# A change to a kernel

A Trainium2 kernel in raw Bass. Each change is traced through the code before it is run; then its result is given, and at the end why.

## The inputs

From the reference program:

~~~python
kernel_name = 'mk_gps_d1_gnn_r8_8b9cd9'
~~~

The reference program's inputs, by name, type and shape:

~~~text
x: float32 [6250, 512]
src: int32 [100000]
dst: int32 [100000]
L0_gnn_W_self: float32 [512, 512]
L0_gnn_W_neigh: float32 [512, 512]
L0_gnn_bias: float32 [512]
L0_gnn_gamma: float32 [512]
L0_gnn_beta: float32 [512]
L0_mix_w_qkv: float32 [1536, 512]
L0_mix_w_out: float32 [512, 512]
L0_mix_b_out: float32 [512]
L0_ffn_gate_w: float32 [8, 512]
L0_ffn_gate_b: float32 [8]
L0_ffn_sw1: float32 [2, 256, 512]
L0_ffn_sb1: float32 [2, 256]
L0_ffn_sw2: float32 [2, 512, 256]
L0_ffn_sb2: float32 [2, 512]
L0_ffn_rw1: float32 [8, 256, 512]
L0_ffn_rb1: float32 [8, 256]
L0_ffn_rw2: float32 [8, 512, 256]
L0_ffn_rb2: float32 [8, 512]
~~~

## The kernel

This version passes the check below. Parts that the changes do not touch are left out, as marked.

~~~python
from contextlib import ExitStack
import concourse.bass as bass
from concourse import mybir
ALU = mybir.AluOpType
ACT = mybir.ActivationFunctionType
AX_X = mybir.AxisListType.X
F32 = mybir.dt.float32
F16 = mybir.dt.float16
I32 = mybir.dt.int32
U32 = mybir.dt.uint32
RMAX = bass.bass_isa.ReduceOp.max
N, D = 6250, 512
E_EDGES = 100000
T = 125
NT = N // T
G = 2
NG = NT // G
GT = G * T
KC = D // 128
SLOTS = 17
SPAN = SLOTS * 128
EPAD = E_EDGES + SPAN
EP, EC = 125, E_EDGES // 125
# ... lines 24 to 38 left out
def gps_layer_kernel(nc, x, edges, dst_flat, w_kv, w_q, w_sn, w_out, w_gate, w_1, w_2, b_1, b_2, rows, gate_b, out):
# ... lines 40 to 46 left out
    with ExitStack() as ctx:
        def sb(name, shape, dt):
            return ctx.enter_context(nc.sbuf_tensor(name, shape, dt))
        names = """
            dst_in kvq_in sn_in w1_in w2_in small_in rows_in wout_in
            consts iota_set ident_set
            mx_done mx_all mx_scale w_conv_hi w_conv_lo
            edge_cast edge_viol edge_cnt edge_sum edge_step sched_set
            x_in0 x_in1 ln_step ln_var ln_rs ln_out
            xn_hi xn_lo tab_out0 tab_out1 xt_ps xt_hi xt_lo xt_out
            k_ps k_neg v_ps k_exp k_relu v_sb kf ksum_add ctx_ps
# ... lines 58 to 66 left out
        sem = {n: ctx.enter_context(nc.semaphore(n)) for n in names}
# ... lines 68 to 82 left out
        ones = sb("ones", [128, 1], F32)
# ... lines 84 to 87 left out
        iota_f = sb("iota_f", [128, T], F32)
# ... lines 89 to 94 left out
        after = ohs[0:T, 0:2 * 3 * 2 * NT].bitcast(F32).rearrange("p (r n) -> p r n", r=3)
        row2 = ohs[0:T, 2 * 6 * NT:2 * 6 * NT + 2 * 64].bitcast(F32).rearrange("p (r n) -> p r n", r=4)
# ... lines 97 to 106 left out
        sched = sb("sched", [1, 2, 64], I32)
# ... lines 108 to 122 left out
        before = sb("before", [T, NE], F16)
# ... lines 124 to 129 left out
        wk = sb("wk", [T, NT, 2], F32)
        pos = sb("pos", [T, NT, 2], I32)
# ... lines 132 to 142 left out
        def carve(region, n, dt=F32, parts=128):
            words = n if dt == F32 else n // 2
            v = region[0:parts, at[0]:at[0] + words]
            at[0] += words
            assert at[0] <= region.shape[1]
            return v if dt == F32 else v.bitcast(dt)
# ... lines 149 to 158 left out
        tg = carve(region1, 2 * 2 * D, F16).rearrange("p (c n) -> p c n", c=2)
        tTc = carve(region1, 2 * KC * CH, F16).rearrange("p (s k n) -> p s k n", s=2, k=KC)
        gelc = carve(region1, 2 * CH).rearrange("p (c n) -> p c n", c=2)
        hTc = carve(region1, 2 * 2 * CH, F16).rearrange("p (s c n) -> p s c n", s=2, c=2)
        ysb = carve(region1, 2 * D).rearrange("p (c n) -> p c n", c=2)
        b2bc = carve(region1, NE * D).rearrange("p (e n) -> p e n", e=NE)
        region2 = sb("region2", [128, 11168], F32)
        at[0] = 0
        Wkv = carve(region2, 2 * KC * 2 * D, F16).rearrange("p (s k n) -> p s k n", s=2, k=KC)
        WoutT = carve(region2, KC * D).rearrange("p (k n) -> p k n", k=KC)
        ctxT = carve(region2, KC * 128).rearrange("p (k n) -> p k n", k=KC)
        Mf = carve(region2, KC * D).rearrange("p (k n) -> p k n", k=KC)
        cnt = carve(region2, 64)
# ... lines 172 to 182 stand in the diff
        qe = carve(region2, KC * GT).rearrange("p (k n) -> p k n", k=KC)
        hh = carve(region2, G * D)
        qr = hh[:, 0:KC * GT].rearrange("p (k n) -> p k n", k=KC)
        hh = hh[0:T, :].rearrange("p (j n) -> p j n", j=G)
        qh = carve(region2, 2 * KC * GT, F16).rearrange("p (s k n) -> p s k n", s=2, k=KC)
        mean = carve(region2, G * D, parts=T).rearrange("p (j n) -> p j n", j=G)
        tn = carve(region2, G * D, parts=T).rearrange("p (j n) -> p j n", j=G)
        tab2 = carve(region2, 2 * G * D, F16, T).rearrange("p (j n) -> p j n", j=G)
        tT = carve(region2, 2 * KC * GT, F16).rearrange("p (s k n) -> p s k n", s=2, k=KC)
        x2 = carve(region2, G * D, parts=T).rearrange("p (j n) -> p j n", j=G)
        mT = carve(region2, 2 * KC * GT, F16).rearrange("p (s k n) -> p s k n", s=2, k=KC)
        at[0] = 0
        tTd = [carve(region2, 2 * KC * GT, F16).rearrange("p (s k n) -> p s k n", s=2, k=KC) for _ in range(2)]
        geld = [carve(region2, 2 * GT).rearrange("p (c n) -> p c n", c=2) for _ in range(NS)]
        hTd = [carve(region2, 2 * 2 * GT, F16).rearrange("p (s c n) -> p s c n", s=2, c=2) for _ in range(NS)]
        acc = carve(region2, G * D, parts=T).rearrange("p (j n) -> p j n", j=G)
        yr = carve(region2, G * 2 * D, parts=T).rearrange("p (j k n) -> p j k n", j=G, k=2)
        res = carve(region2, G * D, parts=T).rearrange("p (j n) -> p j n", j=G)
        sb2 = carve(region2, 2 * D, parts=T).rearrange("p (j n) -> p j n", j=2)
        bank = [ctx.enter_context(nc.psum_tensor(f"bank{b}", [128, 512], F32)) for b in range(8)]
# ... lines 203 to 219 left out
        wlist = [(w_kv, region1[:, 0:2 * 2048], Wkv.rearrange("p s k n -> p s (k n)"), KVQ, "kvq_in"),
                 (w_q, region1[:, 2 * 2048:3 * 2048], Wq[:].rearrange("p s k n -> p s (k n)"), KVQ, "kvq_in"),
                 (w_sn, region2[:, 4096:8192], Wsn[:].rearrange("p s k n -> p s (k n)"), SN, "sn_in")]
# ... lines 223 to 225 left out
        wmm = nc.tensor.matmul
        def three(ps, xh, xl, wh, wl, first, last):
            wmm(ps, xh, wh, start=first, stop=False)
            wmm(ps, xh, wl, start=False, stop=False)
            return wmm(ps, xl, wh, start=False, stop=last)
        def past(i):
            return not isinstance(i, int) or i > 0
        def of(eng, value):
            return value if isinstance(value, int) else eng.to_reg(value)
        block = ctx.enter_context(nc.Block())
        @block.sync
        def _(sp):
            sp.dma_start(d_i[0:EP, :], dst_flat[0:E_EDGES].rearrange("(p c) -> p c", p=EP)).then_inc(sem["dst_in"], 16)
            sp.dma_start(n_i[0:EP, :], dst_flat[1:E_EDGES + 1].rearrange("(p c) -> p c", p=EP)).then_inc(sem["dst_in"], 16)
            sp.dma_start(wgf[:], w_gate).then_inc(sem["small_in"], 16)
            sp.dma_start(b1[:], b_1).then_inc(sem["small_in"], 16)
            sp.dma_start(gateb_bc[:], gate_b.partition_broadcast(128)).then_inc(sem["small_in"], 16)
            for r, t in enumerate((bias_bc, gamma_bc, beta_bc)):
# ... lines 244 to 250 stand in the diff
            sp.dma_start(WoutT, w_out.rearrange("p (k n) -> p k n", k=KC)).then_inc(sem["wout_in"], 16)
            sp.dma_start(Mf[0:T, 0, :], rows[3:4, :].partition_broadcast(T)).then_inc(sem["wout_in"], 16)
            def nodes(i):
                for j in range(G):
                    if past(i):
                        sp.wait_ge(sem["ln_out"], 2 * i + j - 1)
                    sp.dma_start(xa[j], x[bass.ds(i * GT + j * T, T), :]).then_inc(pair("x_in")[j], 16)
            nodes(0)
            with sp.Fori(1, NG) as i:
                nodes(i)
            def edge_steps(g, j):
                t = 2 * g + j
                first = sp.value_load(sched[0:1, 0, bass.ds(t, 1)], min_val=0, max_val=E_EDGES)
                lo = sp.value_load(sched[0:1, 1, bass.ds(t, 1)], min_val=0, max_val=4000)
                hi = sp.value_load(sched[0:1, 1, bass.ds(t + 1, 1)], min_val=1, max_val=4000)
                with sp.Fori(lo, hi) as r:
# ... lines 267 to 270 left out
                    off = nc.s_assert_within((first + (r - lo) * SPAN) * 2, 0, 2 * E_EDGES,
                                              skip_runtime_bounds_check_because="a tile has edges / SPAN steps, rounded up")
                    sp.dma_start(ebuf[j][:], edges[bass.ds(off, 2 * SPAN)].rearrange("(p q) -> p q", p=128)).then_inc(sem["e_in"], 16)
            sp.wait_ge(sem["sched_set"], 1)
# ... lines 275 to 279 left out
            def load_xt(i):
                if past(i):
                    sp.wait_ge(sem["h_ps"], 2 * i)
                sp.dma_start(xTg.rearrange("p s k n -> p (s k n)"), xnt[bass.ds(i, 1), :, :].rearrange("a p n -> (a p) n")).then_inc(sem["xt_in"], 16)
            def load_x(i):
                if past(i):
                    sp.wait_ge(sem["h_res"], 2 * i)
                sp.dma_start(xg, x[bass.ds(i * GT, GT), :].rearrange("(j p) n -> p j n", j=G)).then_inc(sem["xg_in"], 16)
            def store_x2(i):
                sp.wait_ge(sem["x2_sb"], 2 * i + 2)
                sp.dma_start(x2d[bass.ds(i * GT, GT), :].rearrange("(j p) n -> p j n", j=G), x2).then_inc(sem["x2_out"], 16)
            def store_normalised(i):
                sp.wait_ge(sem["tn_hi"], 2 * i + 2)
                sp.wait_ge(sem["tn_lo"], 2 * i + 2)
                sp.dma_start(table2[bass.ds(i * GT, GT), :].rearrange("(j p) n -> p j n", j=G), tab2).then_inc(sem["rows2_out"], 16)
                sp.wait_ge(sem["tt_sb"], 2 * i + 2)
                sp.dma_start(x2t[bass.ds(i, 1), :, :].rearrange("a p n -> (a p) n"), tT.rearrange("p s k n -> p (s k n)")).then_inc(sem["x2t_out"], 16)
# ... lines 297 to 311 left out
            with sp.Fori(1, NG - 1) as i:
# ... lines 313 to 315 left out
            sp.wait_ge(sem["agg_end"], NT)
# ... lines 317 to 320 left out
            for e in range(NE):
# ... lines 322 to 325 left out
                with sp.Fori(lo if e else 1, hi) as r:
# ... lines 327 to 329 left out
                    sp.dma_start(idx[:], slots[bass.ds(off, CH), :].rearrange("(p c) o -> p (c o)", p=128)).then_inc(sem["ix_in"], 16)
# ... lines 331 to 335 left out
            def load_turned(i, b, used=True):
                if used:
                    sp.wait_ge(sem["d_f1"], 2 * i - 2)
                sp.dma_start(tTd[b].rearrange("p s k n -> p (s k n)"), x2t[bass.ds(i, 1), :, :].rearrange("a p n -> (a p) n")).then_inc(pair("dt_in")[b], 16)
            def loads(i):
                if past(i):
                    sp.wait_ge(sem["d_res"], 2 * i)
                sp.dma_start(acc, x2d[bass.ds(i * GT, GT), :].rearrange("(j p) n -> p j n", j=G)).then_inc(sem["dx_in"], 16)
            def store(i):
                sp.wait_ge(sem["d_res"], 2 * i + 2)
                sp.dma_start(out[bass.ds(i * GT, GT), :].rearrange("(j p) n -> p j n", j=G), res).then_inc(sem["d_out"], 16)
# ... lines 347 to 349 left out
            with sp.Fori(0, (NG - 3) // 2) as m:
# ... lines 351 to 364 left out
        def _(pool):
# ... lines 366 to 386 left out
            def tabs(i):
# ... lines 388 to 390 left out
                for j in range(G):
                    pool.wait_ge(sem["xn_lo"], 2 * i + j + 1)
                    pool.dma_start(table[bass.ds(i * GT + j * T, T), :], tab[j]).then_inc(pair("tab_out")[j], 16)
# ... lines 394 to 398 left out
            def xt_store(i):
                for j in range(G):
                    pool.wait_ge(sem["xt_lo"], 2 * i + j + 1)
                pool.dma_start(xnt[bass.ds(i, 1), :, :].rearrange("a p n -> (a p) n"), xT.rearrange("p s k n -> p (s k n)")).then_inc(sem["xt_out"], 16)
# ... lines 403 to 407 left out
            with pool.Fori(0, NG - 1) as i:
# ... lines 409 to 417 left out
            def gathers(g, j):
                t = 2 * g + j
                lo = pool.value_load(sched[0:1, 1, bass.ds(t, 1)], min_val=0, max_val=4000)
                hi = pool.value_load(sched[0:1, 1, bass.ds(t + 1, 1)], min_val=1, max_val=4000)
                with pool.Fori(lo, hi) as r:
                    edges_in, rows_free = pool.to_reg((r + 1) * 16), pool.to_reg(r + 1)
                    pool.wait_ge(sem["consts"], 1)
                    pool.wait_ge(sem["e_in"], edges_in)
                    pool.wait_ge(sem["agg_half"], rows_free)
                    for s in range(SPLIT):
                        pool.indirect_dma_start(
                            out=ring[:, s, :], out_offset=None, in_=table,
                            in_offset=bass.IndirectOffsetOnAxis(ap=ebuf[j][:, 2 * s:2 * s + 1].bitcast(U32), axis=0),
                        ).then_inc(sem["gathered_a"], 16)
                    pool.wait_ge(sem["consts"], 1)
                    pool.wait_ge(sem["agg_ps"], rows_free)
                    for s in range(SPLIT, SLOTS):
                        pool.indirect_dma_start(
                            out=ring[:, s, :], out_offset=None, in_=table,
                            in_offset=bass.IndirectOffsetOnAxis(ap=ebuf[j][:, 2 * s:2 * s + 1].bitcast(U32), axis=0),
                        ).then_inc(sem["gathered_b"], 16)
            def dispatch(i):
                placed_in = of(pool, GATE_STEPS * i + 17)
                pool.wait_ge(sem["consts"], 1)
                pool.wait_ge(sem["gate_dve"], placed_in)
                for j in range(G):
                    for k in range(2):
                        pool.indirect_dma_start(
# ... lines 446 to 451 stand in the diff
            gathers(0, 1)
            pool.wait_ge(sem["slots_out"], 32)
            gathers(1, 0)
            gathers(1, 1)
            gathers(2, 0)
            gathers(2, 1)
            with pool.Fori(2, NG - 1) as i:
                gathers(i + 1, 0)
                dispatch(i - 2)
                gathers(i + 1, 1)
            dispatch(NG - 3)
            dispatch(NG - 2)
            dispatch(NG - 1)
            pool.wait_ge(sem["agg_end"], NT)
            pool.wait_ge(sem["rows2_out"], 16 * NG)
            def rows_of(r):
                rows_free = of(pool, 2 * r)
                pool.wait_ge(sem["consts"], 1)
                if past(r):
                    pool.wait_ge(sem["ct_ps"], rows_free)
                for c in range(2):
                    pool.indirect_dma_start(
                        out=tg[:, c, :], out_offset=None, in_=table2,
                        in_offset=bass.IndirectOffsetOnAxis(ap=idx[:, c:c + 1].bitcast(U32), axis=0),
# ... lines 476 to 480 left out
            with pool.Fori(1, total) as r:
                list_in = pool.to_reg((r + 1) * 16)
                pool.wait_ge(sem["consts"], 1)
# ... lines 484 to 487 left out
            pool.wait_ge(sem["consts"], 1)
# ... lines 489 to 491 left out
            def chosen_rows(i):
# ... lines 493 to 495 left out
                pool.tensor_copy(yi[:], pos[:, bass.ds(2 * i, 2), :].rearrange("p j k -> p (j k)")).then_inc(sem["yi_set"], 1)
                pool.tensor_copy(wcur[:], wk[:, bass.ds(2 * i, 2), :].rearrange("p j k -> p (j k)")).then_inc(sem["yi_set"], 1)
                slots_in = of(pool, 2 * i + 2)
                pool.wait_ge(sem["consts"], 1)
                pool.wait_ge(sem["yi_set"], slots_in)
                for j in range(G):
                    for k in range(2):
                        pool.indirect_dma_start(
                            out=yr[:, j, k, :], out_offset=None, in_=yd,
                            in_offset=bass.IndirectOffsetOnAxis(ap=yi[:, 2 * j + k:2 * j + k + 1].bitcast(U32), axis=0),
# ... lines 506 to 508 left out
            with pool.Fori(1, NG) as i:
                chosen_rows(i)
        @block.scalar
        def _(act):
# ... lines 513 to 525 left out
            def features(i):
                for j in range(G):
# ... lines 528 to 534 left out
                    act.activation(vf[j], bank[4 + j][0:T, :], ACT.Copy, scale=sv[0:T, S_KV:S_KV + 1]).then_inc(sem["v_sb"], 1)
# ... lines 536 to 548 left out
            with act.Fori(1, NG - 1) as i:
# ... lines 550 to 570 left out
            def gate(i):
# ... lines 572 to 574 left out
                for j in range(G):
                    act.activation(ge[:, j, :], gl[:, j, :], ACT.Exp, bias=gs[:, j, 0:1], accum_out=gs[:, j, 1:2]).then_inc(sem["gate_exp"], 1)
# ... lines 577 to 607 left out
            with act.Fori(2, NG) as i:
# ... lines 609 to 612 left out
            act.wait_ge(sem["agg_end"], NT)
# ... lines 614 to 632 left out
            def store_rows(n):
# ... lines 634 to 636 left out
                act.dma_start(yd[bass.ds(off, CH), :].rearrange("(p c) n -> p c n", p=128), ysb).then_inc(sem["y_st"], 16)
            turned_rows(0)
            for e in range(NE):
# ... lines 640 to 644 left out
                with act.Fori(lo + 1, hi) as r:
# ... lines 646 to 653 left out
                    for c in range(2):
                        f = 2 * e + c
                        act.activation(geld[e][:, c, :], two(e)[:, c, :], ACT.Gelu, bias=b1[:, f:f + 1],
                                       scale=sv[:, S_W1:S_W1 + 1]).then_inc(sem["d_gelu"], 1)
                    act.wait_ge(sem["d_gelu"], 4 * i + 2 * e + 2)
                    if past(i):
                        act.wait_ge(sem["d_f2"], 2 * i)
                    act.activation(hTd[e][:, 0], geld[e], ACT.Copy, scale=sg[:, HB:HB + 1]).then_inc(sem["d_hi"], 1)
            act.wait_ge(sem["x2_out"], 16 * NG)
            act.wait_ge(sem["rows2_out"], 16 * NG)
            act.wait_ge(sem["x2t_out"], 16 * NG)
            shared(0)
            with act.Fori(1, NG) as i:
# ... lines 667 to 676 stand in the diff
            pe.wait_ge(sem["w_conv_lo"], NW + 1)
            for name, start in (("ring_in", 1), ("agg_half", 1), ("agg_ps", 1), ("cp_ps", 1), ("y_sb", 3), ("y_st", 16)):
                pe.nop().then_inc(sem[name], start)
            def turn(i):
                for j in range(G):
                    pe.wait_ge(sem["ln_out"], 2 * i + j + 1)
                    if past(i):
                        pe.wait_ge(sem["xt_lo"], 2 * i + j - 1)
                    for k in range(KC):
                        last = pe.transpose(four(j)[:, k, :], xn[j][:, k * 128:(k + 1) * 128], ident[0:T, 0:T])
                    last.then_inc(sem["xt_ps"], 1)
            def keys_values(i):
                for j in range(G):
# ... lines 690 to 693 left out
                    for b, done, used in ((2, "k_ps", "k_relu"), (4, "v_ps", "v_sb")):
# ... lines 695 to 701 left out
            def context(i):
                for j in range(G):
                    pe.wait_ge(sem["kf"], 2 * i + j + 1)
                    pe.wait_ge(sem["v_sb"], 2 * i + j + 1)
                    for p in range(KC):
                        c = slice(128 * p, 128 * p + 128)
                        last = wmm(bank[6][:, c], vf[j][:, c], kf[j][:, c], start=False, stop=False, skip_group_check=True)
                    last.then_inc(sem["ctx_ps"], 1)
            turn(0)
            keys_values(0)
            turn(1)
            context(0)
            with pe.Fori(1, NG - 1) as i:
                keys_values(i)
                turn(i + 1)
# ... lines 717 to 722 stand in the diff
            last.then_inc(sem["ksum_ps"], 1)
            pe.wait_ge(sem["ctx_sb"], 1)
            pe.wait_ge(sem["wout_in"], 32)
            for p in range(KC):
                wmm(bank[p][:, :], ctxT[:, p, :], WoutT[:, p, :], start=True, stop=True).then_inc(sem["m_ps"], 1)
            def aggregate(g, j):
                t = 2 * g + j
                lo = pe.value_load(sched[0:1, 1, bass.ds(t, 1)], min_val=0, max_val=4000)
                hi = pe.value_load(sched[0:1, 1, bass.ds(t + 1, 1)], min_val=1, max_val=4000)
                if past(t):
                    pe.wait_ge(sem["mean_sb"], t)
                wmm(bank[6][0:T, :], zeros16[0:1, 0:T], zeros16[0:1, :], start=True, stop=False, skip_group_check=True)
                wmm(bank[7][0:T, 0:1], zeros16[0:1, 0:T], zeros16[0:1, 0:1], start=True, stop=False, skip_group_check=True)
                with pe.Fori(lo, hi) as r:
                    pe.wait_ge(sem["onehot_cnt"], r + 1)
                    wmm(bank[7][0:T, 0:1], ohc[:], ones16[:], start=False, stop=False, skip_group_check=True)
                    pe.wait_ge(sem["gathered_a"], (r + 1) * (16 * SPLIT))
                    for s in range(SLOTS):
                        if s == SPLIT:
                            pe.wait_ge(sem["gathered_b"], (r + 1) * (16 * (SLOTS - SPLIT)))
                        for part in range(2):
                            last = wmm(bank[6][0:T, :], oh[:, s, :], ring[:, s, part * D:(part + 1) * D],
# ... lines 745 to 750 left out
                wmm(bank[6][0:T, 0:1], zeros16[0:1, 0:T], zeros16[0:1, 0:1], start=False, stop=True, skip_group_check=True).then_inc(sem["agg_end"], 1)
# ... lines 752 to 768 left out
            def places(i):
                pe.wait_ge(sem["gate_dve"], GATE_STEPS * i + 9)
                for j in range(G):
                    ps = bank[3][0:T, 8 * j:8 + 8 * j]
                    wmm(ps, tri16[0:T, 0:T], chosen[:, j, :], start=True, stop=False)
                    if j:
                        wmm(ps, ones16w[0:T, 0:T], chosen[:, 0, :], start=False, stop=False)
                    last = wmm(ps, ones16w[0:T, 0:T], before[:], start=False, stop=True)
                last.then_inc(sem["pos_ps"], 1)
            def group(i, prev, nxt):
# ... lines 779 to 781 left out
                for c in range(KC):
                    for k in range(KC):
                        f = slice(128 * c, 128 * c + 128)
                        ps = two(4 + c // 2)[:, c % 2, :]
                        wmm(ps, Wq[:, 0, k, f], xTg[:, 0, k, :], start=(k == 0), stop=False)
                        wmm(ps, Wq[:, 0, k, f], xTg[:, 1, k, :], start=False, stop=False)
                        last = wmm(ps, Wq[:, 1, k, f], xTg[:, 0, k, :], start=False, stop=(k == KC - 1))
# ... lines 789 to 797 left out
                for j in range(G):
# ... lines 799 to 809 left out
                    if j == 0:
# ... lines 811 to 813 left out
                        for c in range(2):
                            pe.wait_ge(sem["q_u"], 4 * i + 2 * c + 2)
                            for k in range(2):
                                last = wmm(two(c)[:, k, :], blk[:], qe[:, 2 * c + k, :], start=True, stop=True)
                            last.then_inc(sem["den_ps"], 1)
                        if nxt is not None:
                            aggregate(nxt, 0)
                        if prev is not None:
                            pe.wait_ge(sem["mt_lo"], 2 * i + 2)
                            gate(prev)
                pe.wait_ge(sem["mh_done"], 1)
                pe.wait_ge(sem["q_hi"], 2 * i + 2)
                pe.wait_ge(sem["q_lo"], 2 * i + 2)
                for j in range(G):
                    for k in range(KC):
                        last = three(bank[j][0:T, :], qh[:, 0, k, both(j)], qh[:, 1, k, both(j)],
                                     Mh[:, 0, k, :], Mh[:, 1, k, :], k == 0, k == KC - 1)
                    last.then_inc(sem["att_ps"], 1)
                if prev is not None:
# ... lines 833 to 838 stand in the diff
            aggregate(0, 1)
            group(0, None, 1)
            group(1, 0, 2)
            with pe.Fori(2, NG - 1) as i:
                group(i, i - 1, i + 1)
            group(NG - 1, NG - 2, None)
            turn_normalised(NG - 1)
            pe.wait_ge(sem["gate_dve"], GATE_STEPS * (NG - 2) + 12)
            gate(NG - 1)
            places(NG - 1)
            pe.wait_ge(sem["gate_dve"], GATE_STEPS * NG)
            wmm(bank[2][0:T, 0:NE], ones16w[0:T, 0:T], before[:], start=True, stop=True).then_inc(sem["cnt_ps"], 1)
            pe.wait_ge(sem["sched2_set"], 1)
# ... lines 852 to 862 left out
            def hidden(e, r):
# ... lines 864 to 867 left out
                for c in range(2):
                    f = slice(256 * (NS + e) + 128 * c, 256 * (NS + e) + 128 * c + 128)
                    ps = bank[0][:, c * CH:(c + 1) * CH]
                    for k in range(KC):
                        wmm(ps, w1(0, k, f), tTc[:, 0, k, :], start=(k == 0), stop=False)
                        wmm(ps, w1(0, k, f), tTc[:, 1, k, :], start=False, stop=False)
                        last = wmm(ps, w1(1, k, f), tTc[:, 0, k, :], start=False, stop=(k == KC - 1))
# ... lines 875 to 887 left out
            for e in range(NE):
# ... lines 889 to 894 left out
                with pe.Fori(lo + 1, hi) as r:
# ... lines 896 to 899 left out
            def hidden_shared(i, b, e):
# ... lines 901 to 904 left out
                for c in range(2):
                    f = slice(256 * e + 128 * c, 256 * e + 128 * c + 128)
                    ps = two(e)[:, c, :]
                    for k in range(KC):
                        wmm(ps, w1(0, k, f), tTd[b][:, 0, k, :], start=(k == 0), stop=False)
                        wmm(ps, w1(0, k, f), tTd[b][:, 1, k, :], start=False, stop=False)
                        last = wmm(ps, w1(1, k, f), tTd[b][:, 0, k, :], start=False, stop=(k == KC - 1))
# ... lines 912 to 931 left out
            with pe.Fori(0, (NG - 1) // 2) as m:
# ... lines 933 to 938 left out
            project_shared(NG - 1, 1)
        @block.vector
        def _(dve):
            tt, ts, stt = dve.tensor_tensor, dve.tensor_scalar, dve.scalar_tensor_tensor
            for t, v in ((ones, 1.0), (ones16, 1.0), (half, -0.5), (zeros16, 0.0), (ones16w, 1.0), (mx, 0.0), (before, 0.0)):
                dve.memset(t[:], v).then_inc(sem["consts"], 1)
            dve.memset(no_nodes, 0).then_inc(sem["disp_set"], 1)
            dve.wait_ge(sem["ident_set"], 6)
            dve.tensor_copy(iota_f[:], iota_i[:]).then_inc(sem["iota_set"], 1)
            dve.wait_ge(sem["iota_set"], 1)
            dve.tensor_copy(iota_e[:], iota_f[:, 0:NE]).then_inc(sem["iota_set"], 1)
            dve.wait_ge(sem["iota_set"], 2)
            ts(eoff[:], iota_e[:], float(CAP), None, ALU.mult).then_inc(sem["disp_set"], 1)
# ... lines 952 to 958 stand in the diff
            dve.wait_ge(sem["edge_cast"], 2)
            dve.wait_ge(sem["iota_set"], 3)
            tt(junk[0:EP, :], d_i[0:EP, :], n_i[0:EP, :], ALU.is_gt).then_inc(sem["edge_viol"], 1)
# ... lines 962 to 1005 stand in the diff
            dve.wait_ge(sem["small_in"], 48)
            dve.tensor_reduce(mg[:, GW:GW + 1], wgf[:], AX_X, ALU.max, apply_absolute_value=True).then_inc(sem["mx_done"], 1)
            dve.tensor_reduce(mg[:, HB:HB + 1], b1[:], AX_X, ALU.max, apply_absolute_value=True).then_inc(sem["mx_done"], 1)
            dve.wait_ge(sem["mx_done"], NW + 2)
            n0 = 0
            for grp in (KVQ, SN, W1, W2):
                n1 = n0 + sum(w[3] == grp for w in wlist)
                r = dve.tensor_reduce(mg[:, grp:grp + 1], mx[:, n0:n1], AX_X, ALU.max)
                n0 = n1
                r.then_inc(sem["mx_done"], 1)
            dve.wait_ge(sem["mx_done"], NW + 6)
            dve.memset(mg[:, 7:8], 0.0).then_inc(sem["mx_all"], 1)
            dve.wait_ge(sem["mx_all"], 2)
            def scales(c0, c1, sm, n):
                ts(ma[:, c0:c1], ma[:, c0:c1], 2.0 ** -40, None, ALU.max).then_inc(sm, 1)
                dve.wait_ge(sm, n + 1)
                ts(mp[:, c0:c1].bitcast(I32), ma[:, c0:c1].bitcast(I32), 0x7F800000, None, ALU.bitwise_and).then_inc(sm, 1)
                dve.wait_ge(sm, n + 2)
                ts(sg[:, c0:c1].bitcast(I32), mp[:, c0:c1].bitcast(I32), -1.0, float((127 + 14 + 127) << 23), ALU.mult, ALU.add).then_inc(sm, 1)
                dve.wait_ge(sm, n + 3)
                ts(si[:, c0:c1].bitcast(I32), sg[:, c0:c1].bitcast(I32), -1.0, float(254 << 23), ALU.mult, ALU.add).then_inc(sm, 1)
# ... lines 1027 to 1030 left out
            for col, grp, f in ((S_KV, KVQ, 1 / XS), (S_Q, KVQ, 1 / (8 * XS)), (S_H, SN, 1 / XS), (S_W1, W1, 1 / XS), (S_G, GW, 1 / XS)):
                ts(sv[:, col:col + 1], si[:, grp:grp + 1], f, None, ALU.mult).then_inc(sem["mx_scale"], 1)
            tt(sv[:, S_W2:S_W2 + 1], si[:, W2:W2 + 1], si[:, HB:HB + 1], ALU.mult).then_inc(sem["mx_scale"], 1)
            for n, (_, held, dst, grp, _) in enumerate(wlist):
                dve.wait_ge(sem["w_conv_hi"], n + 1)
                stt(dst[:, 1, :], held, sg[:, grp:grp + 1], dst[:, 0, :], ALU.mult, ALU.subtract).then_inc(sem["w_conv_lo"], 1)
            dve.wait_ge(sem["w_conv_hi"], NW + 1)
            stt(Wg[:, 1].rearrange("p k n -> p (k n)"), wgf[:], sg[:, GW:GW + 1], Wg[:, 0].rearrange("p k n -> p (k n)"),
                ALU.mult, ALU.subtract).then_inc(sem["w_conv_lo"], 1)
            def statistics(i, src):
# ... lines 1041 to 1043 left out
                for j in range(G):
                    stats_in = of(dve, 4 * i + j + 1)
                    dve.wait_ge(sem["consts"], 1)
                    dve.wait_ge(sem["ln_step"], stats_in)
                    dve.bn_aggr(mv[:, j, :], st[:, j, :]).then_inc(sem["ln_step"], 1)
                for j in range(G):
                    dve.wait_ge(sem["ln_step"], 4 * i + 2 + j + 1)
                    ts(vs[:, j, :], mv[:, j, 1:2], EPS, XS ** -2, ALU.add, ALU.mult).then_inc(sem["ln_var"], 1)
            def normal(i, src, ready, done, f):
# ... lines 1053 to 1056 left out
                for j in range(G):
                    stats_in = of(dve, base + j + 1)
                    dve.wait_ge(sem["consts"], 1)
# ... lines 1060 to 1062 left out
                ts(vs[:], mv[:, :, 1:2], EPS, f, ALU.add, ALU.mult).then_inc(done, 1)
                dve.wait_ge(done, base + 5)
                ts(rs[:].bitcast(I32), vs[:].bitcast(I32), -0.5, float(0x5F3759DF), ALU.mult, ALU.add).then_inc(done, 1)
                for n in range(NEWTON):
# ... lines 1067 to 1069 left out
                    tt(y0[:, :, None], y0[:, :, None], vs[:], ALU.mult).then_inc(done, 1)
                    dve.wait_ge(done, base + 8 + 3 * n)
                    stt(rs[:], y0[:, :, None], 1.5, rs[:], ALU.add, ALU.mult).then_inc(done, 1)
            def rows_a(i):
                statistics(i, xa)
                for j in range(G):
# ... lines 1076 to 1078 left out
                    if past(i):
                        dve.wait_ge(sem["xt_ps"], 2 * i + j - 1)
                    ts(xn[j], xa[j], mv[:, j, 0:1], rs[:, j, :], ALU.subtract, ALU.mult).then_inc(sem["ln_out"], 1)
                for j in range(G):
                    dve.wait_ge(sem["xn_hi"], 2 * i + j + 1)
                    tt(tab[j][:, D:2 * D], xn[j], tab[j][:, 0:D], ALU.subtract).then_inc(sem["xn_lo"], 1)
            def keys(i):
                for j in range(G):
                    dve.wait_ge(sem["k_ps"], 2 * i + j + 1)
                    ts(ke[j], bank[2 + j][0:T, :], sv[0:T, S_KV:S_KV + 1], 0.0, ALU.mult, ALU.min).then_inc(sem["k_neg"], 1)
                for j in range(G):
                    dve.wait_ge(sem["k_relu"], 2 * i + j + 1)
                    dve.wait_ge(sem["k_exp"], 2 * i + j + 1)
# ... lines 1092 to 1108 stand in the diff
                hi = dve.value_load(sched[0:1, 1, bass.ds(t + 1, 1)], min_val=1, max_val=4000)
                value = of(dve, 3 + t)
                dve.wait_ge(sem["consts"], 1)
                dve.wait_ge(sem["iota_set"], value)
                with dve.Fori(lo, hi) as r:
                    dve.wait_ge(sem["e_in"], (r + 1) * 16)
                    dve.wait_ge(sem["agg_ps"], r + 1)
                    tt(oh, iota_f[:, None, :].broadcast_to([128, SLOTS, T]),
                       ebuf[j][:, 1:2 * SLOTS:2][:, :, None].broadcast_to([128, SLOTS, T]), ALU.is_equal).then_inc(sem["onehot"], 1)
                    dve.wait_ge(sem["onehot"], r + 1)
                    with nc.allow_low_precision("counts of at most 17 are whole numbers in float16"):
                        dve.tensor_reduce(ohc[:], oh.rearrange("p s n -> p n s"), AX_X, ALU.add).then_inc(sem["onehot_cnt"], 1)
                ts(iota_f[:], iota_f[:], float(T), None, ALU.add).then_inc(sem["iota_set"], 1)
            dve.wait_ge(sem["ctx_ps"], 2 * NG + 1)
            tt(ctxT, bank[6][:, :].rearrange("p (k n) -> p k n", k=KC), blk[:, None, :].broadcast_to([128, KC, 128]),
               ALU.mult).then_inc(sem["ctx_sb"], 1)
            dve.wait_ge(sem["wout_in"], 32)
            dve.wait_ge(sem["rows_in"], 48)
            tt(beta_bc[0:T, :], beta_bc[0:T, :], Mf[0:T, 0, :], ALU.add).then_inc(sem["beta_set"], 1)
            dve.wait_ge(sem["ksum_ps"], 1)
            ts(ksum[:], bank[7][:, 0:KC], 1e-30, None, ALU.max).then_inc(sem["ksum_sb"], 1)
            dve.wait_ge(sem["ksum_sb"], 1)
            dve.reciprocal(kinv[:], ksum[:]).then_inc(sem["kinv_set"], 1)
            dve.wait_ge(sem["kinv_set"], 1)
            dve.wait_ge(sem["beta_set"], 1)
            for p in range(KC):
                dve.wait_ge(sem["m_ps"], p + 1)
                ts(Mf[:, p, :], bank[p][:, :], kinv[:, p:p + 1], None, ALU.mult).then_inc(sem["mf_set"], 1)
            dve.wait_ge(sem["mf_set"], KC)
            dve.tensor_reduce(mg[:, MH:MH + 1], Mf.rearrange("p k n -> p (k n)"), AX_X, ALU.max,
# ... lines 1139 to 1144 stand in the diff
            ts(sv[:, S_ATT:S_ATT + 1], si[:, MH:MH + 1], 1 / QS, None, ALU.mult).then_inc(sem["mh_scale"], 1)
            dve.wait_ge(sem["mh_hi"], 1)
            stt(Mh[:, 1].rearrange("p k n -> p (k n)"), Mf.rearrange("p k n -> p (k n)"), sg[:, MH:MH + 1],
                Mh[:, 0].rearrange("p k n -> p (k n)"), ALU.mult, ALU.subtract).then_inc(sem["mh_done"], 1)
            dve.wait_ge(sem["mh_done"], 1)
            def means(g, j):
                dve.wait_ge(sem["agg_end"], 2 * g + j + 1)
                ts(dg[:, j, 0:1], bank[7][0:T, 0:1], 1.0, None, ALU.max).then_inc(sem["deg_step"], 1)
                dve.wait_ge(sem["deg_step"], 4 * g + 2 * j + 1)
                dve.reciprocal(dg[:, j, 1:2], dg[:, j, 0:1]).then_inc(sem["deg_step"], 1)
                dve.wait_ge(sem["deg_step"], 4 * g + 2 * j + 2)
                if past(g):
                    dve.wait_ge(sem["mt_ps"], 2 * g)
                ts(mean[:, j, :], bank[6][0:T, :], dg[:, j, 1:2], None, ALU.mult).then_inc(sem["mean_sb"], 1)
            def split_normalised(i):
                for j in range(G):
                    dve.wait_ge(sem["tn_hi"], 2 * i + j + 1)
                    tt(tab2[:, j, D:2 * D], tn[:, j, :], tab2[:, j, 0:D], ALU.subtract).then_inc(sem["tn_lo"], 1)
            def gate(i):
# ... lines 1164 to 1168 left out
                dve.wait_ge(sem["consts"], 1)
# ... lines 1170 to 1173 left out
                dve.wait_ge(sem["consts"], 1)
# ... lines 1175 to 1177 left out
                ts(gs[:, :, 0:1], g8[:, :, 0:1], -1.0, None, ALU.mult).then_inc(done, 1)
# ... lines 1179 to 1181 left out
                tt(choice[:], iota_e[0:T, None, None, :].broadcast_to([T, G, 2, NE]),
                   gif[:, :, :, None].broadcast_to([T, G, 2, NE]), ALU.is_equal).then_inc(done, 1)
                dve.wait_ge(done, base + 8)
                tt(chosen[:], choice[:, :, 0, :], choice[:, :, 1, :], ALU.add).then_inc(done, 1)
# ... lines 1186 to 1188 left out
                tt(wk[:, bass.ds(2 * i, 2), :], ew[:], gs[:, :, 2:3].broadcast_to([T, G, 2]), ALU.mult).then_inc(done, 1)
            def places(i):
                done, base = sem["gate_dve"], GATE_STEPS * i
                dve.wait_ge(sem["pos_ps"], i + 1)
                tt(place[:], bank[3][0:T, 0:16].rearrange("p (j e) -> p j e", j=G),
                   eoff[0:T, None, :].broadcast_to([T, G, NE]), ALU.add).then_inc(done, 1)
                dve.wait_ge(done, base + 12)
                tt(placed[:], choice[:], place[:, :, None, :].broadcast_to([T, G, 2, NE]), ALU.mult).then_inc(done, 1)
# ... lines 1197 to 1202 left out
                dve.tensor_copy(pos[:, bass.ds(2 * i, 2), :], posf[:]).then_inc(done, 1)
                ts(tok[:], tok[:], GT, None, ALU.add).then_inc(done, 1)
                tt(before[:], before[:], chosen[:, 0, :], ALU.add).then_inc(done, 1)
                dve.wait_ge(done, base + 18)
                tt(before[:], before[:], chosen[:, 1, :], ALU.add).then_inc(done, 1)
                assert GATE_STEPS == 19
            def group(i, prev, nxt):
                for c in range(2):
# ... lines 1211 to 1215 left out
                    ts(qe[:, cc, :], two(4 + c), sv[:, S_Q:S_Q + 1], 0.0, ALU.mult, ALU.min).then_inc(sem["q_neg"], 1)
                for j in range(G):
                    dve.wait_ge(sem["mt_hi"], 2 * i + j + 1)
                    tt(mT[:, 1, :, both(j)], four(2 + j), mT[:, 0, :, both(j)], ALU.subtract).then_inc(sem["mt_lo"], 1)
                for c in range(2):
# ... lines 1221 to 1223 left out
                    tt(qe[:, cc, :], qe[:, cc, :], qr[:, cc, :], ALU.add).then_inc(sem["q_phi"], 1)
# ... lines 1225 to 1228 left out
                for c in range(2):
                    cc = slice(2 * c, 2 * c + 2)
                    dve.wait_ge(sem["den_ps"], 2 * i + c + 1)
                    ts(qr[:, cc, :], two(c), 1e-8, None, ALU.add).then_inc(sem["q_den"], 1)
# ... lines 1233 to 1236 left out
                for c in range(2):
                    cc = slice(2 * c, 2 * c + 2)
                    dve.wait_ge(sem["q_hi"], 2 * i + c + 1)
                    tt(qh[:, 1, cc, :], qe[:, cc, :], qh[:, 0, cc, :], ALU.subtract).then_inc(sem["q_lo"], 1)
# ... lines 1241 to 1247 left out
                tt(xg, xg, beta_bc[0:T, None, :].broadcast_to([T, G, D]), ALU.add).then_inc(sem["xb"], 1)
# ... lines 1249 to 1252 left out
                for j in range(G):
                    stt(hh[:, j, :], hh[:, j, :], mv[:, j, 0:1], gamma_bc[0:T, :], ALU.subtract, ALU.mult).then_inc(sem["h_gam"], 1)
# ... lines 1255 to 1267 left out
                for j in range(G):
                    if past(i):
                        dve.wait_ge(sem["tn_lo"], 2 * i)
                    ts(tn[:, j, :], x2[:, j, :], mv[:, j, 0:1], rs[:, j, :], ALU.subtract, ALU.mult).then_inc(sem["tn_sb"], 1)
# ... lines 1272 to 1280 left out
            with dve.Fori(2, NG - 1) as i:
# ... lines 1282 to 1286 left out
            CN, KA, KB, SH = (row2[:, r, :] for r in range(4))
            P0, P1, P2 = (after[:, r, :] for r in range(3))
            stepped = sem["cnt_step"]
            dve.wait_ge(sem["agg_end"], NT)
            dve.wait_ge(sem["cnt_ps"], 1)
            ts(CN[:, 0:NE], bank[2][0:T, 0:NE], CH - 1.0, 1.0 / CH, ALU.add, ALU.mult).then_inc(stepped, 1)
            dve.memset(KA, 0.0).then_inc(stepped, 1)
            dve.memset(KB, 0.0).then_inc(stepped, 1)
            dve.wait_ge(stepped, 3)
            ts(sched2[:, 0:NE], CN[:, 0:NE], -0.5 + 0.5 / CH, 2.0, ALU.add, ALU.max).then_inc(stepped, 1)
# ... lines 1297 to 1299 left out
            dve.tensor_copy(KA[:, 1:NE + 1], sched2[:, 0:NE]).then_inc(stepped, 1)
            ts(SH[:, 0:NE], sched2[:, 0:NE], float(CH), -float(CAP), ALU.mult, ALU.add).then_inc(stepped, 1)
            dve.tensor_copy(P2, P0).then_inc(stepped, 1)
            n = 8
            for e in range(1, NE):
                dve.wait_ge(stepped, n)
                ts(P1, P0, float(e * CAP), SH[:, e - 1:e], ALU.is_ge, ALU.mult).then_inc(stepped, 1)
                dve.wait_ge(stepped, n + 1)
                tt(P2, P2, P1, ALU.add).then_inc(stepped, 1)
                n += 2
            a, b, d = KA, KB, 1
            while d < NE + 1:
                dve.wait_ge(stepped, n)
                dve.tensor_copy(b[:, 0:d], a[:, 0:d]).then_inc(stepped, 1)
                tt(b[:, d:NE + 1], a[:, d:NE + 1], a[:, 0:NE + 1 - d], ALU.add).then_inc(stepped, 1)
# ... lines 1315 to 1318 left out
            dve.wait_ge(sem["agg_end"], NT)
# ... lines 1320 to 1331 left out
            def low(r):
                dve.wait_ge(sem["c_hi"], r + 1)
                stt(hTc[:, 1], gelc, sg[:, HB:HB + 1], hTc[:, 0], ALU.mult, ALU.subtract).then_inc(sem["c_lo"], 1)
            turned_rows(0)
            for e in range(NE):
# ... lines 1337 to 1342 left out
                with dve.Fori(lo + 1, hi) as r:
# ... lines 1344 to 1348 left out
            tt(sb2[:, 0, :], sb2[:, 0, :], sb2[:, 1, :], ALU.add).then_inc(sem["sb2_sum"], 1)
            dve.wait_ge(sem["sb2_sum"], 1)
            def combine(i):
                for e in range(NS):
                    dve.wait_ge(sem["d_hi"], 2 * i + e + 1)
                    stt(hTd[e][:, 1], geld[e], sg[:, HB:HB + 1], hTd[e][:, 0], ALU.mult, ALU.subtract).then_inc(sem["d_lo"], 1)
                dve.wait_ge(sem["dx_in"], 16 * (i + 1))
                tt(acc, acc, sb2[:, 0:1, :].broadcast_to([T, G, D]), ALU.add).then_inc(sem["sb2_sum"], 1)
# ... lines 1357 to 1370 left out
            with dve.Fori(1, NG) as i:
# ... lines 1372 to 1374 left out
def kernel(**inputs):
# ... lines 1376 to 1382 left out
    src = np.concatenate([a["src"], np.zeros(SPAN, np.int32)]).astype(np.int32)
    dst = np.concatenate([a["dst"], np.full(SPAN, N, np.int32)]).astype(np.int32)
# ... lines 1385 to 1411 left out
~~~

## The check

Each version is built for the chip and then run in the instruction-level simulator with its race detector on. The run must end, and the outputs must be finite and agree with the reference within bounds. A version can fail by a data race, a semaphore race, a deadlock, NaN or inf, wrong values, a read of memory that it has not written, or a refusal by the build. The simulator fills memory that was never written with NaN and refuses most reads of bytes that still belong to an earlier tile. The race detector takes semaphore waits and drains, with what follows from them, as order. Queue order serves between TensorE's matmuls and transposes, except in the row-tile case below; on another engine it does not order a compute instruction's write after an earlier compute instruction's read, whatever the distance. It also counts as data races, when nothing orders them, two engines on one PSUM bank and 32-partition quadrant, reads included; two matmuls from different row tiles of one tiling mode into one bank and quadrant; and two Pool instructions in which different Q7 cores both read or both write the same 16 partitions, the cores being counted from each operand's start partition. A wait on an engine's compute instruction covers its earlier compute instructions. Most reads of SBUF or PSUM bytes last written under another tensor's name are refused, padding included.

## Change 1, to the kernel above

~~~diff
--- before.py
+++ after.py
@@ -172,11 +172,11 @@
         thr = carve(region2, 64)
         row = carve(region2, 8 * 64, parts=1).rearrange("p (r n) -> p r n", r=8)
         tri = carve(region2, 128)
+        d_f = carve(region2, EC)
+        junk = carve(region2, EC)
         at[0] = 0
         d_i = carve(region2, EC).bitcast(I32)
         n_i = carve(region2, EC).bitcast(I32)
-        d_f = carve(region2, EC)
-        junk = carve(region2, EC)
         at[0] = 0
         xg = carve(region2, G * D, parts=T).rearrange("p (j n) -> p j n", j=G)
         xTg = carve(region2, 2 * KC * GT, F16).rearrange("p (s k n) -> p s k n", s=2, k=KC)
@@ -244,7 +244,6 @@
                 sp.dma_start(t[:], rows[r:r + 1, :].partition_broadcast(128)).then_inc(sem["rows_in"], 16)
             for src, held, _, _, loaded in wlist:
                 sp.dma_start(held, src).then_inc(sem[loaded], 16)
-            sp.wait_ge(sem["edge_cnt"], NT - 1)
             sp.wait_ge(sem["edge_viol"], 2)
             sp.wait_ge(sem["w_conv_hi"], NW + 1)
             sp.wait_ge(sem["w_conv_lo"], NW + 1)
@@ -446,6 +445,7 @@
                             out=slots, out_offset=bass.IndirectOffsetOnAxis(ap=posi[:, j, k:k + 1].bitcast(U32), axis=0),
                             in_=tok[:, j:j + 1], in_offset=None,
                         ).then_inc(sem["scat"], 16)
+            pool.wait_ge(sem["sched_set"], 1)
             gathers(0, 0)
             pool.wait_ge(sem["mf_max"], 1)
             pool.partition_all_reduce(ma[:, 6:7], mg[:, 6:7], 128, RMAX).then_inc(sem["mh_all"], 1)
@@ -667,10 +667,7 @@
                 shared(i)
         @block.tensor
         def _(pe):
-            pe.wait_ge(sem["edge_cnt"], NT - 1)
-            pe.wait_ge(sem["edge_viol"], 2)
-            pe.wait_ge(sem["consts"], 7)
-            wmm(bank[7][0:1, 0:52], ones[0:EP, :], cnt[0:EP, 0:52], start=True, stop=True).then_inc(sem["edge_sum"], 1)
+            pe.wait_ge(sem["consts"], 8)
             pe.wait_ge(sem["ident_set"], 6)
             wmm(bank[6][:, :], zeros16[0:1, 0:128], zeros16[0:1, :], start=True, stop=False, skip_group_check=True).then_inc(sem["ctx_ps"], 1)
             pe.wait_ge(sem["w_conv_hi"], NW + 1)
@@ -717,6 +714,9 @@
                 context(i)
             keys_values(NG - 1)
             context(NG - 1)
+            pe.wait_ge(sem["edge_cnt"], NT)
+            pe.wait_ge(sem["v_sb"], 2 * NG)
+            wmm(bank[5][0:1, 0:52], ones[0:EP, :], cnt[0:EP, 0:52], start=True, stop=True).then_inc(sem["edge_sum"], 1)
             pe.wait_ge(sem["ksum_add"], 2 * NG + 1)
             for p in range(KC):
                 last = wmm(bank[7][:, p:p + 1], kacc[:, 128 * p:128 * p + 128], ones[0:T, :], start=(p == 0), stop=True, skip_group_check=True)
@@ -833,6 +833,7 @@
                     places(prev)
                 if nxt is not None:
                     aggregate(nxt, 1)
+            pe.wait_ge(sem["sched_set"], 1)
             pe.wait_ge(sem["ksum_sb"], 1)
             pe.wait_ge(sem["mf_set"], KC)
             aggregate(0, 0)
@@ -952,7 +953,7 @@
             dve.wait_ge(sem["ident_set"], 9)
             dve.tensor_copy(ident16[:], ident[:]).then_inc(sem["disp_set"], 1)
             dve.tensor_copy(tri16[:], tri[:]).then_inc(sem["disp_set"], 1)
-            ts(thr[:, 0:NT], iota_f[:, 0:NT], float(T), None, ALU.mult).then_inc(sem["iota_set"], 1)
+            ts(thr[:, 0:NT + 1], iota_f[:, 0:NT + 1], float(T), None, ALU.mult).then_inc(sem["iota_set"], 1)
             dve.wait_ge(sem["dst_in"], 32)
             dve.tensor_copy(d_f[0:EP, :], d_i[0:EP, :]).then_inc(sem["edge_cast"], 1)
             dve.memset(cnt[0:EP, :], 0.0).then_inc(sem["edge_cast"], 1)
@@ -962,44 +963,6 @@
             dve.wait_ge(sem["edge_viol"], 1)
             dve.tensor_reduce(cnt[0:EP, 51:52], junk[0:EP, :], AX_X, ALU.add).then_inc(sem["edge_viol"], 1)
             dve.wait_ge(sem["edge_viol"], 2)
-            ts(junk[0:EP, :], d_f[0:EP, :], thr[0:EP, 1:2], 0.0, ALU.is_lt, ALU.add,
-               accum_out=cnt[0:EP, 1:2]).then_inc(sem["edge_cnt"], 1)
-            with dve.Fori(2, NT) as t:
-                dve.wait_ge(sem["edge_cnt"], t - 1)
-                ts(junk[0:EP, :], d_f[0:EP, :], thr[0:EP, bass.ds(t, 1)], 0.0, ALU.is_lt, ALU.add,
-                   accum_out=cnt[0:EP, bass.ds(t, 1)]).then_inc(sem["edge_cnt"], 1)
-            dve.wait_ge(sem["edge_sum"], 1)
-            CS, ST, EN, KA, KB, U = (row[:, r, :] for r in range(6))
-            dve.tensor_copy(CS[:, 0:52], bank[7][0:1, 0:52]).then_inc(sem["edge_step"], 1)
-            dve.memset(KA[:], 0.0).then_inc(sem["edge_step"], 1)
-            dve.memset(KB[:], 0.0).then_inc(sem["edge_step"], 1)
-            dve.wait_ge(sem["edge_step"], 3)
-            dve.memset(CS[:, NT:NT + 1], float(E_EDGES)).then_inc(sem["edge_step"], 1)
-            ts(U[:, 0:1], CS[:, 51:52], 1.0, None, ALU.min).then_inc(sem["edge_step"], 1)
-            dve.wait_ge(sem["edge_step"], 5)
-            ts(U[:, 1:2], U[:, 0:1], -1.0, 1.0, ALU.mult, ALU.add).then_inc(sem["edge_step"], 1)
-            ts(U[:, 2:3], U[:, 0:1], float(E_EDGES), None, ALU.mult).then_inc(sem["edge_step"], 1)
-            dve.wait_ge(sem["edge_step"], 7)
-            ts(ST[:, 0:NT], CS[:, 0:NT], U[:, 1:2], None, ALU.mult).then_inc(sem["edge_step"], 1)
-            ts(EN[:, 0:NT], CS[:, 1:NT + 1], U[:, 1:2], U[:, 2:3], ALU.mult, ALU.add).then_inc(sem["edge_step"], 1)
-            dve.wait_ge(sem["edge_step"], 9)
-            tt(EN[:, 0:NT], EN[:, 0:NT], ST[:, 0:NT], ALU.subtract).then_inc(sem["edge_step"], 1)
-            dve.wait_ge(sem["edge_step"], 10)
-            ts(EN[:, 0:NT], EN[:, 0:NT], SPAN - 1.0, 1.0 / SPAN, ALU.add, ALU.mult).then_inc(sem["edge_step"], 1)
-            dve.wait_ge(sem["edge_step"], 11)
-            ts(sched[:, 1, 0:NT], EN[:, 0:NT], -0.5 + 1.0 / 8192, 1.0, ALU.add, ALU.max).then_inc(sem["edge_step"], 1)
-            dve.wait_ge(sem["edge_step"], 12)
-            dve.tensor_copy(KA[:, 1:NT + 1], sched[:, 1, 0:NT]).then_inc(sem["edge_step"], 1)
-            a, b, d, n = KA, KB, 1, 13
-            while d < NT + 1:
-                dve.wait_ge(sem["edge_step"], n)
-                dve.tensor_copy(b[:, 0:d], a[:, 0:d]).then_inc(sem["edge_step"], 1)
-                tt(b[:, d:NT + 1], a[:, d:NT + 1], a[:, 0:NT + 1 - d], ALU.add).then_inc(sem["edge_step"], 1)
-                a, b, d, n = b, a, 2 * d, n + 2
-            dve.wait_ge(sem["edge_step"], n)
-            dve.tensor_copy(sched[:, 1, 0:NT + 1], a[:, 0:NT + 1]).then_inc(sem["edge_step"], 1)
-            dve.wait_ge(sem["edge_step"], n + 1)
-            dve.tensor_copy(sched[:, 0, 0:NT], ST[:, 0:NT]).then_inc(sem["sched_set"], 1)
             for n, (_, held, _, grp, loaded) in enumerate(wlist):
                 dve.wait_ge(sem[loaded], 16 * sum(w[3] == grp for w in wlist))
                 dve.tensor_reduce(mx[:, n:n + 1], held, AX_X, ALU.max, apply_absolute_value=True).then_inc(sem["mx_done"], 1)
@@ -1092,17 +1055,57 @@
                     dve.wait_ge(sem["ctx_ps"], 2 * i + 1)
                     dve.wait_ge(sem["ksum_add"], 2 * i + 1)
                     tt(kf[j], ke[j], kr[j], ALU.add).then_inc(sem["kf"], 1)
+            def counts(i):
+                for j in range(G):
+                    if past(2 * i + j):
+                        dve.wait_ge(sem["edge_cnt"], 2 * i + j)
+                    ts(junk[0:EP, :], d_f[0:EP, :], thr[0:EP, bass.ds(2 * i + j + 1, 1)], 0.0, ALU.is_lt, ALU.add,
+                       accum_out=cnt[0:EP, bass.ds(2 * i + j + 1, 1)]).then_inc(sem["edge_cnt"], 1)
             def lo_t(i):
                 for j in range(G):
                     dve.wait_ge(sem["xt_hi"], 2 * i + j + 1)
                     tt(xT[:, 1, :, both(j)], four(j), xT[:, 0, :, both(j)], ALU.subtract).then_inc(sem["xt_lo"], 1)
             rows_a(0)
             lo_t(0)
+            counts(0)
             with dve.Fori(0, NG - 1) as i:
                 rows_a(i + 1)
                 keys(i)
                 lo_t(i + 1)
+                counts(i + 1)
             keys(NG - 1)
+            dve.wait_ge(sem["edge_sum"], 1)
+            CS, ST, EN, KA, KB, U = (row[:, r, :] for r in range(6))
+            dve.tensor_copy(CS[:, 0:52], bank[5][0:1, 0:52]).then_inc(sem["edge_step"], 1)
+            dve.memset(KA[:], 0.0).then_inc(sem["edge_step"], 1)
+            dve.memset(KB[:], 0.0).then_inc(sem["edge_step"], 1)
+            dve.wait_ge(sem["edge_step"], 3)
+            dve.memset(CS[:, NT:NT + 1], float(E_EDGES)).then_inc(sem["edge_step"], 1)
+            ts(U[:, 0:1], CS[:, 51:52], 1.0, None, ALU.min).then_inc(sem["edge_step"], 1)
+            dve.wait_ge(sem["edge_step"], 5)
+            ts(U[:, 1:2], U[:, 0:1], -1.0, 1.0, ALU.mult, ALU.add).then_inc(sem["edge_step"], 1)
+            ts(U[:, 2:3], U[:, 0:1], float(E_EDGES), None, ALU.mult).then_inc(sem["edge_step"], 1)
+            dve.wait_ge(sem["edge_step"], 7)
+            ts(ST[:, 0:NT], CS[:, 0:NT], U[:, 1:2], None, ALU.mult).then_inc(sem["edge_step"], 1)
+            ts(EN[:, 0:NT], CS[:, 1:NT + 1], U[:, 1:2], U[:, 2:3], ALU.mult, ALU.add).then_inc(sem["edge_step"], 1)
+            dve.wait_ge(sem["edge_step"], 9)
+            tt(EN[:, 0:NT], EN[:, 0:NT], ST[:, 0:NT], ALU.subtract).then_inc(sem["edge_step"], 1)
+            dve.wait_ge(sem["edge_step"], 10)
+            ts(EN[:, 0:NT], EN[:, 0:NT], SPAN - 1.0, 1.0 / SPAN, ALU.add, ALU.mult).then_inc(sem["edge_step"], 1)
+            dve.wait_ge(sem["edge_step"], 11)
+            ts(sched[:, 1, 0:NT], EN[:, 0:NT], -0.5 + 1.0 / 8192, 1.0, ALU.add, ALU.max).then_inc(sem["edge_step"], 1)
+            dve.wait_ge(sem["edge_step"], 12)
+            dve.tensor_copy(KA[:, 1:NT + 1], sched[:, 1, 0:NT]).then_inc(sem["edge_step"], 1)
+            a, b, d, n = KA, KB, 1, 13
+            while d < NT + 1:
+                dve.wait_ge(sem["edge_step"], n)
+                dve.tensor_copy(b[:, 0:d], a[:, 0:d]).then_inc(sem["edge_step"], 1)
+                tt(b[:, d:NT + 1], a[:, d:NT + 1], a[:, 0:NT + 1 - d], ALU.add).then_inc(sem["edge_step"], 1)
+                a, b, d, n = b, a, 2 * d, n + 2
+            dve.wait_ge(sem["edge_step"], n)
+            dve.tensor_copy(sched[:, 1, 0:NT + 1], a[:, 0:NT + 1]).then_inc(sem["edge_step"], 1)
+            dve.wait_ge(sem["edge_step"], n + 1)
+            dve.tensor_copy(sched[:, 0, 0:NT], ST[:, 0:NT]).then_inc(sem["sched_set"], 1)
             def onehots(g, j):
                 t = 2 * g + j
                 lo = dve.value_load(sched[0:1, 1, bass.ds(t, 1)], min_val=0, max_val=4000)
@@ -1139,6 +1142,7 @@
                               apply_absolute_value=True).then_inc(sem["mf_max"], 1)
             dve.wait_ge(sem["disp_set"], 4)
             dve.wait_ge(sem["slots_out"], 32)
+            dve.wait_ge(sem["sched_set"], 1)
             onehots(0, 0)
             dve.wait_ge(sem["mh_all"], 1)
             scales(MH, MH + 1, sem["mh_scale"], 0)
~~~

### Trace

1. Hunks in order.
 - Carve: `d_f` and `junk` move from behind `n_i` to behind `tri` in region2.
 - Sync: the `edge_cnt` wait for NT-1 goes; `edge_viol` and `w_conv` waits stay.
 - Pool: `sched_set` wait before `gathers(0, 0)`.
 - PE start: `edge_cnt`, `edge_viol` and `consts` 7 waits and the bank 7 sum go; `pe.wait_ge(sem["consts"], 8)` comes in.
 - PE after `context(NG - 1)`: waits on `edge_cnt` NT and `v_sb` 2*NG, sum into bank 5.
 - PE before `aggregate(0, 0)`: `sched_set` wait.
 - Vector: `thr` has NT+1 columns; the count loop and schedule chain leave the start; `counts(i)` joins the feature loop; the schedule follows `keys(NG - 1)` and reads bank 5; `sched_set` wait before `onehots(0, 0)`.

2. Space in words per partition. `Wkv` is 8192 halves, so 0..4096. `WoutT` ends at 6144, `ctxT` at 6656, `Mf` at 8704, `cnt` at 8768, `thr` at 8832, `row` at 9344, `tri` at 9472. `d_f` takes 9472..10272 and `junk` 10272..11072. The region has 11168 words, so 96 words (384 bytes) remain and the carve assertion holds.

3. Do weights overwrite the edge data? `w_sn` stages in 4096..8192, `WoutT` loads into 4096..6144, and the `Mf` row starts at 6656; none reaches 8704. `d_i` and `n_i` (0..1600) lie under `Wkv`. Their reads finish before `dve.wait_ge(sem["edge_viol"], 2)`, ahead of the maxima on which the scales depend. The exact wait of the `Wkv` conversion is left out; its scale producer is still behind that Vector wait.

4. Later aliases. `xg` 1024, `xTg` 1000, `qe` 1000, `hh` 1024, `qh` 1000, `mean` 1024, `tn` 1024, `tab2` 1024, `tT` 1000 end at 9120; `x2` ends at 10144 and `mT` at 11144. Thus `x2` and `mT` cover `d_f` and `junk`. They depend on means, hence on `agg_end`, and PE begins aggregation only after `pe.wait_ge(sem["sched_set"], 1)`. That increment follows the count waits, so the old reads are finished. Whether an unseen view uses 9472..11072 in the feature phase cannot be told from the printed lines.

5. Counts. `counts(0)` writes columns 1 and 2; the second waits for `edge_cnt` 1. Loop i=0 calls `counts(1)`, with waits 2 and 3 and columns 3 and 4. A middle trip, i=11, calls `counts(12)`: waits 24 and 25, columns 25 and 26. The last, i=23, calls `counts(24)`: waits 48 and 49, columns 49 and 50. The total is 50 = NT, matching the PE wait. Column 51 keeps the violation sum and column 0 the memset zero. `thr` column 50 comes from `iota_f[:, 0:NT + 1]`, inside 125 columns, and `iota_set` 3 is awaited. Column 50 of the sum is then replaced by `E_EDGES` as before. Each `junk` rewrite waits for the previous instruction.

6. The removed PE waits on `edge_viol`: is column 51 ordered before the sum? The `edge_cnt` NT wait covers earlier Vector instructions, including the reduction and the memset. The same applies to `ones`.

7. Bank 5. `v_ps` uses banks 4 and 5, and ScalarE reads them into `vf`. The `v_sb` 2*NG wait covers the last read, `bank[4 + j]` with j=1. The sum writes [0:1, 0:52] with `start=True`, which sets its own columns fresh. Vector copies the same 52 columns after `edge_sum`. The later q products on the 4/5 views follow PE's `sched_set` wait, and `m_ps` uses banks 0..3. The Trainium skill's PSUM page makes bank × quadrant the unit to guard; these waits guard it.

8. Schedule readers. Sync has its own `sched_set` wait before the edge loads; Pool, PE and Vector each gain one. Could Pool block Vector? Pool may wait in `gathers(0, 0)` for `agg_half` 2, needing `onehots(0, 0)`. Vector raises `mf_max`, then reaches `onehots(0, 0)`, and waits for `mh_all` only after it. PE passes `ksum_sb` and `mf_set` from Vector. No circle appears here.

9. The first PE wait: can `consts` reach 8? The printed producer is `for t, v in ((ones, 1.0), (ones16, 1.0), (half, -0.5), (zeros16, 0.0), (ones16w, 1.0), (mx, 0.0), (before, 0.0))` with one increment of 1 each. That is 7. The next instruction, `dve.memset(no_nodes, 0)`, increments `disp_set`, as its wait for 4 confirms: `no_nodes`, `eoff`, `ident16`, `tri16`. The Vector lines from its block header to the maxima are all printed, and none gives `consts` an eighth increment.

10. Could another engine supply it? The setup lines of Pool and ScalarE are left out, so this is open in principle. The printed waits on `consts` elsewhere ask only for 1, and the old PE wait asked for 7, the length of the list. The diff adds no memset and no increment of `consts`. On the printed lines the value stops at 7.

11. Consequence. PE halts at its first instruction, before the zero matmul that raises `ctx_ps`, before its `nop` seeds of `ring_in`, `agg_half` and `agg_ps`, and before `turn(0)`. Vector goes through the maxima and `rows_a(0)`, then `lo_t(0)` waits for `xt_hi`, which needs `xt_ps` from PE. Vector blocks, ScalarE lacks transposes, Sync waits for `ln_out` or `sched_set`, and Pool waits for the schedule. Nothing left can raise `consts`.

12. Weighing. The carve, counts, bank 5 handover and schedule waits all close. The wait for 8 against seven printed increments would stop every schedule at PE's start. The forecast is a hang; the remaining doubt is an increment in the omitted setup lines.

Verdict before the run: it deadlocks (chance of passing: 24 in 100).

### Result

The version deadlocked.

~~~text
DeadlockException: Deadlock detected!
simulate(): machine quiescent with 11 timeline(s) still parked — deadlock:
  The program has branches, so an instruction said to be still to come may never run.
  Core 0: PE is stuck at I-3026 (EventSemaphore, just before kernel.py:672): consts (Sem108) is 7 and must be >= 8. Everything found on this core that adds to it has run; DVE I-6442 (Memset, kernel.py:945) is the last in program order.
  Core 0: DVE is stuck at I-6559 (TensorTensor, kernel.py:1067): xt_hi (Sem133) is 0 and must be >= 1. ACT I-1985 (Activation, kernel.py:543) would add 1, but ACT is stuck at it; 5 more instructions would add to it.
  Core 0: PL is stuck at I-990 (EventSemaphore, just before kernel.py:401): xt_lo (Sem134) is 0 and must be >= 1. DVE I-6559 (TensorTensor, kernel.py:1067) would add 1, but DVE is stuck at it; 3 more instructions would add to it.
  Core 0: ACT is stuck at I-1985 (Activation, kernel.py:543): xt_ps (Sem132) is 0 and must be >= 1. PE I-3040 (Matmult, kernel.py:683) would add 1, but comes 11 instr
~~~

## Trying a fix

Steps 9 to 11 found it: PE's first wait, `pe.wait_ge(sem["consts"], 8)`, asks for 8, while the message reports `consts` at 7 with every adder run, the last being the Vector memset at line 945. The wait has to ask for 7, the length of that printed list.

~~~diff
--- before.py
+++ after.py
@@ -668,5 +668,5 @@
         @block.tensor
         def _(pe):
-            pe.wait_ge(sem["consts"], 8)
+            pe.wait_ge(sem["consts"], 7)
             pe.wait_ge(sem["ident_set"], 6)
             wmm(bank[6][:, :], zeros16[0:1, 0:128], zeros16[0:1, :], start=True, stop=False, skip_group_check=True).then_inc(sem["ctx_ps"], 1)
~~~

Seven increments meet a wait for 7, so PE reaches the zero matmul, its nop seeds and `turn(0)`, which frees ScalarE, Vector and Pool in turn. The zero operands and `ones` are then written. The new risk is what the hang hid: an omitted view over 9472..11072 during the feature loop, or an omitted semaphore count. The count waits, the 11072 of 11168 words and the bank 5 waits close on the printed lines, which outweighs it. Chance of passing: 80 in 100.

The patched version passed the check.

The run confirms that seven increments meet the wait, and the check found no second fault behind the hang; the patched version was not run on a chip. The patch cures the fault, adds no order and gives up no part of the change. The moved counts, the carve and the bank 5 handover passed together, so no hunk is proven alone.

## Why change 1 failed

The deciding rule comes from the code: a wait above the sum of all increments is never met. The kernel before the change asked for exactly that sum at the head of the same block, which covered all seven fills, `ones` and `zeros16` included. The Trainium skill's page on debugging hangs lists unsatisfiable semaphore waits as a cause of kernel hangs, so a chip would be expected to hang too; not run.

The trace in hindsight. The forecast of a hang was right. Step 9 decided it by its count. Step 10 left open an increment in the omitted Pool and ScalarE setup lines; the message settles that there is none.

One step is partly false. Step 11 says "Pool waits for the schedule"; Pool was stuck earlier, in `xt_store`.

Step 4 left unseen views of words 9472 to 11072 open. The patched version keeps this layout and shows no fault there in the simulator. Step 8 did not trace who raises `slots_out`; those lines are left out.

To carry over. When a change moves or rewrites a wait, add up the increments of that semaphore across the engines that can run without the wait being passed, and compare the sum with the new value; an extra memset beside the counted ones may signal a different semaphore.
